# A change to a kernel

A Trainium2 kernel in raw Bass. Each change is traced through the code before it is run; then its result is given, and at the end why.

## The inputs

From the reference program:

~~~python
kernel_name = 'mk_conv_preact_d4_conv_nhwc192_r2_9f517b'
~~~

The reference program's inputs, by name, type and shape:

~~~text
x: float32 [4, 32, 32, 96]
L0_conv_in_proj_weight: float32 [384, 96]
L0_conv_out_proj_weight: float32 [96, 192]
L0_conv_x_proj_weight: float32 [4, 44, 192]
L0_conv_dt_projs_weight: float32 [4, 192, 12]
L0_conv_dt_projs_bias: float32 [4, 192]
L0_conv_A_logs: float32 [768, 16]
L0_conv_Ds: float32 [768]
L0_conv_out_norm_weight: float32 [192]
L0_conv_out_norm_bias: float32 [192]
L2_conv_in_proj_w: float32 [384, 96]
L2_conv_in_proj_b: float32 [384]
L2_conv_conv_w: float32 [192, 1, 3, 3]
L2_conv_conv_b: float32 [192]
L2_conv_x_proj_w: float32 [38, 192]
L2_conv_dt_proj_w: float32 [192, 6]
L2_conv_dt_proj_b: float32 [192]
L2_conv_A_log: float32 [192, 16]
L2_conv_Ds: float32 [192]
L2_conv_ln_g: float32 [192]
L2_conv_ln_b: float32 [192]
L2_conv_out_proj_w: float32 [96, 192]
L2_conv_out_proj_b: float32 [96]
L3_conv_in_proj_weight: float32 [384, 96]
L3_conv_out_proj_weight: float32 [96, 192]
L3_conv_x_proj_weight: float32 [4, 44, 192]
L3_conv_dt_projs_weight: float32 [4, 192, 12]
L3_conv_dt_projs_bias: float32 [4, 192]
L3_conv_A_logs: float32 [768, 16]
L3_conv_Ds: float32 [768]
L3_conv_out_norm_weight: float32 [192]
L3_conv_out_norm_bias: float32 [192]
~~~

## The kernel

This version passes the check below. Parts that the changes do not touch are left out, as marked.

~~~python
from contextlib import ExitStack, contextmanager
import concourse.bass as bass
from concourse import mybir
F32 = mybir.dt.float32
BF16 = mybir.dt.bfloat16
ALU = mybir.AluOpType
ACT = mybir.ActivationFunctionType
B, H, W, C = 4, 32, 32, 96
L = H * W
DI = 192
NS = 16
HALF = 512
BLK = 64
NBLK = DI // BLK
# ... lines 15 to 27 left out
def group_norm(nc, name, x_cm, g_cm, group_mean):
    with cleared(nc) as (ctx, sems):
        def sb(n, shape):
            return ctx.enter_context(nc.sbuf_tensor(f"{name}_{n}", shape, F32))
# ... lines 32 to 50 left out
        def _(dve):
# ... lines 52 to 63 left out
            chained(nc.vector.tensor_tensor(spread[:, :], mv[:, :, 0], mean[:, :], ALU.subtract))
            chained(nc.vector.tensor_tensor(spread[:, :], spread[:, :], spread[:, :], ALU.mult))
            chained(nc.vector.tensor_tensor(spread[:, :], spread[:, :], mv[:, :, 1], ALU.add))
            dve.wait_ge(vars_ready, 1)
            chained(nc.vector.tensor_scalar(vare[:, :], ps[:, 1, 0:B], GN_EPS, None, ALU.add))
# ... lines 69 to 71 left out
            chained(nc.vector.tensor_scalar(newton[:, :], newton[:, :], -0.5, 1.5, ALU.mult, ALU.add))
            chained(nc.vector.tensor_tensor(rstd[:, :], rstd[:, :], newton[:, :], ALU.mult))
            for b in range(B):
                chained(nc.vector.tensor_scalar(g_cm[:, b * L:(b + 1) * L], x_cm[:, b * L:(b + 1) * L],
                                                mean[:, b:b + 1], rstd[:, b:b + 1], ALU.subtract, ALU.mult))
# ... lines 77 to 97 left out
    def sb(self, n, shape):
        return self.ctx.enter_context(self.nc.sbuf_tensor(f"{self.name}_{n}", shape, F32))
def motif_layer(nc, x_cm, g_cm, ident, cols, ahead):
    with cleared(nc) as (ctx, sems):
        def sb(n, shape=(128, W, C)):
            return ctx.enter_context(nc.sbuf_tensor(f"motif_{n}", list(shape), F32))
# ... lines 104 to 140 left out
        def _(act):
# ... lines 142 to 146 left out
            for n, (t, rows, chans) in enumerate(maps):
# ... lines 148 to 151 left out
                nc.scalar.activation(r[:, rows, chans], t[:, rows, chans], ACT.Identity,
                                     bias=up[:, :]).then_inc(lifted, 1)
                act.wait_ge(lifted, n + 1)
                nc.scalar.activation(r[:, rows, chans], r[:, rows, chans], ACT.Identity,
                                     bias=down[:, :]).then_inc(rounded, 1)
        @block.sync
        def _(sp):
# ... lines 159 to 162 left out
            for w in ahead:
# ... lines 164 to 169 left out
        def _(dve):
# ... lines 171 to 179 left out
            def floored(n):
# ... lines 181 to 184 left out
                chained(nc.vector.tensor_tensor(d, r, d, ALU.subtract))
            nc.vector.memset(below[:, :, :], 0.0).then_inc(below_ready, 1)
            for w in ahead:
# ... lines 188 to 193 left out
            chained(nc.vector.tensor_scalar(own_by[:, :], even, -1.0, 5.0, ALU.mult, ALU.add))
# ... lines 195 to 204 left out
            chained(nc.vector.scalar_tensor_tensor(out=t, in0=right[inner], scalar=3.0, in1=diag[inner], op0=ALU.mult,
                                                   op1=ALU.add))
            chained(nc.vector.scalar_tensor_tensor(out=t, in0=own[inner], scalar=own_by[:, :], in1=t, op0=ALU.mult,
                                                   op1=ALU.add))
            chained(nc.vector.scalar_tensor_tensor(out=t, in0=cross[inner], scalar=even, in1=t, op0=ALU.mult, op1=ALU.add))
            chained(nc.vector.scalar_tensor_tensor(out=acc[inner], in0=f[inner], scalar=mask_by[:, :], in1=t, op0=ALU.mult,
                                                   op1=ALU.add))
# ... lines 212 to 219 left out
            def edge_sums(edge, view, own, right, diag, cross, base):
                for n, (pe_, po_) in enumerate(((right, own), (own, right), (diag, own), (own, diag), (cross, own))):
                    to = view(edge, n)
                    chained(nc.vector.scalar_tensor_tensor(out=to, in0=pe_, scalar=even, in1=base, op0=ALU.mult,
                                                           op1=ALU.add))
                    chained(nc.vector.scalar_tensor_tensor(out=to, in0=po_, scalar=odd, in1=to, op0=ALU.mult,
                                                           op1=ALU.add))
# ... lines 227 to 230 left out
            for k, n in enumerate((0, 1, 2, 1, 0, 3, 0, 1, 4)):
                ki, kj = divmod(k, 3)
                rows, chans = (slice(None), 5, slice(ki, ki + 2), slice(kj, kj + C - 2)), (slice(None), 5, slice(None), slice(kj, kj + 2))
                chained(nc.vector.tensor_tensor(edge_w[rows], edge_w[rows], edge_w[:, n, :, :][rows[0:1] + rows[2:]], ALU.add))
                chained(nc.vector.tensor_tensor(edge_c[chans], edge_c[chans], edge_c[:, n, :, :][chans[0:1] + chans[2:]],
                                                ALU.add))
            chained(nc.vector.tensor_copy(rim_w(acc), edge_w[:, 5, :, :].rearrange("p (a q) c -> p a q c", q=2)))
            chained(nc.vector.tensor_copy(rim_c(acc), edge_c[:, 5, :, :].rearrange("p w (a q) -> p w a q", q=2)))
            assert done[0] == motif_steps
            for k in range(banks_out):
                dve.wait_ge(back, k + 1)
                xs = x_v[:, :, k * back_bank:(k + 1) * back_bank].rearrange("p q w -> p w q")
                nc.vector.tensor_tensor(xs, xs, ps[0:C, k % 8, :].rearrange("p (w q) -> p w q", w=back_bank),
                                        ALU.add).then_inc(added, 1)
TURN_TILES = 2 * NP * NBLK
GROUPS = 2 * NP
DECAYS, STATES, READS = 3, 3, 2
ACT_LAG, DVE_LAG = 4, 3
SIDE = 64
FINISH = {("z", 0): (0, 1), ("z", 1): (2, 3), ("shift", 0): (12, 13), ("cent", 0): (14, 16), ("cent", 1): (18, 20),
          ("var", 0): (23, 25), ("out", 0): (27, 29)}
PREPARE = [{("u", 0): (5, 6), ("u", 1): (8, 9), ("bc", 0): (10, 11), ("dt", 0): (22, 24), ("dt", 1): (30, 31),
# ... lines 253 to 265 stand in the diff
FILL, FILL_FIRST = 1, 2
FILL_AFTER = {(("z", 1), 1): 4, (("var", 0), 1): 0, (("out", 0), 0): 0, (("out", 0), 1): 0, (("sum", 2), 1): 0,
              (("sum", 1), 0): 0}
COPY_BELOW, COPY_ABOVE = (1, 2, 3), ((13, 13, 14), (11, 11, 12))
def side_uses(r, finish):
    table = {**(FINISH if finish else {}), **PREPARE[r]}
    return sorted((t, key, i) for key, ts in table.items() for i, t in enumerate(ts))
HEAD_SIDES = side_uses(1, False)
TAIL_SIDES = [s for s in side_uses(0, True) if s[1] in FINISH]
class SideBank:
    def __init__(self):
        self.at = {(r, f): {(key, i): n for n, (_, key, i) in enumerate(side_uses(r, f))}
                   for r, f in ((0, False), (0, True), (1, False))}
        first, later, second = (len(self.at[k]) for k in ((0, False), (0, True), (1, False)))
        self.second, self.image = second, later + second
        self.first_image = len(HEAD_SIDES)
        self.later_images = self.first_image + first + second - self.image
    def base(self, b, r, first):
        if first:
            return self.first_image + (len(self.at[0, False]) if r else 0)
# ... lines 286 to 305 left out
               (w.w_dt[32:32 + rank, :, :], hbm["w_dt"][0:rank, :, :]),
               (w.w_dt[SIDE + 32:SIDE + 32 + rank, :, :], hbm["w_dt"][32:32 + rank, :, :])]
    return w
def cross_scan_layer(nc, name, x_cm, g_cm, ident, given, eps):
    DIRS, NT = 2, TURN_TILES
    NJ = DIRS * NBLK // 2
    bank = SideBank()
    with cleared(nc) as (ctx, sems):
        def sb(n, shape, dt=F32):
            return ctx.enter_context(nc.sbuf_tensor(f"{name}_{n}", shape, dt))
        def sem(n):
            sems.append(nc.alloc_semaphore(name=f"{name}_{n}"))
            return sems[-1]
        skip_sum = sb("skip_sum", [128, 2, 2])
        skip_diag = sb("skip_diag", [128, 2, 2, 128])
        w_ob_a = sb("w_ob_a", [128, C])
        w_ob_b = sb("w_ob_b", [BLK, C])
        fold = sb("fold", [128, BLK])
        mean_w = sb("mean_w", [128, 128])
        less_w = sb("less_w", [128, 128])
# ... lines 326 to 332 stand in the diff
        u = sb("u", [128, NJ, L])
        dbl = sb("dbl", [128, 2, L])
        sq_a, sq_b, gate_a, gate_b, y_a, y_b, more = (
            sb(n, [128, L]) for n in ("sq_a", "sq_b", "gate_a", "gate_b", "y_a", "y_b", "more"))
        e_of, l_of = (y_a, sq_a, gate_a), (y_b, sq_b, gate_b)
        delta = sb("delta", [128, NJ, L])
        du_01 = sb("du_01", [128, NJ - 1, L])
        du = [du_01[:, 0, :], du_01[:, 1, :], u[:, NJ - 1, :]]
        delta2 = sb("delta2", [128, DIRS * NBLK, L])
        du2 = sb("du2", [128, DIRS * NBLK, L])
        decay = sb("decay", [128, DECAYS - 1, L])
        state = sb("state", [128, STATES, L])
        read = sb("read", [128, READS, L])
        c_rows = sb("c_rows", [128, 2, L])
        b_rows = sb("b_rows", [128, 2, L])
        bc_dram = nc.dram_tensor(f"{name}_bc_dram", [2, DIRS, 2 * NS, L], F32, kind="Internal").ap()
        y_ps = ctx.enter_context(nc.psum_tensor(f"{name}_y_ps", [128, 3, HALF], F32))
        row_ps = ctx.enter_context(nc.psum_tensor(f"{name}_row_ps", [128, L], F32))
# ... lines 351 to 361 stand in the diff
        du2_in = [sem(f"du2_in{q}") for q in range(DIRS * NBLK)]
        c_in = [sem(f"c_in{d}") for d in range(2)]
        b_in = [sem(f"b_in{d}") for d in range(2)]
        PER_BLOCK = 16 * 2
        MULT0, SCAN0, SUM0, INJECT0, READY0 = NBLK + 1, DECAYS, READS, 1, 2
        class Turn:
            def __init__(self, b, r, first):
                self.b, self.r = b, r
                self.number = b * 2 + r
                self.finish = r == 0 and not first
                self.sides = side_uses(r, self.finish)
                self.table, self.base = bank.at[r, self.finish], bank.base(b, r, first)
                self.next = self.number + 1
                self.next_image = b if r == 0 else ((b + 1) % B)
                self.next_order = 1 - r
                self.done_image = b - 1 if self.finish else None
            def use(self, key, i):
                return self.table[key, i] + self.base
        class Head:
            next, next_image, next_order, done_image, finish = 0, 0, 0, None, False
            sides = HEAD_SIDES
            def use(self, key, i):
                return [(k, h) for _, k, h in HEAD_SIDES].index((key, i))
        class Tail:
            done_image, finish = B - 1, True
            sides = TAIL_SIDES
            base = bank.base(B, 0, False)
            def use(self, key, i):
                return self.base + [(k, h) for _, k, h in TAIL_SIDES].index((key, i))
        def over_turns(eng, turn):
            for r in range(2):
                turn(Turn(0, r, True))
            with eng.Fori(1, B) as b:
                for r in range(2):
                    turn(Turn(b, r, False))
        def wait_side(eng, n):
# ... lines 398 to 404 stand in the diff
                j, half = q // 2, q % 2
                rows = slice(half * BLK, half * BLK + BLK)
                if isinstance(n, int) and n == 0:
                    sp.wait_ge(sp_du, j + 1)
                else:
                    sp.wait_ge(delta_ready, n * NJ + j + 1)
                for side in range(2):
                    to = slice(side * BLK, side * BLK + BLK)
                    sp.dma_start(delta2[to, q, :], delta[rows, j, :]).then_inc(delta2_in[q], 16)
                    sp.dma_start(du2[to, q, :], du[j][rows, :]).then_inc(du2_in[q], 16)
            def store_bc(turn):
                wait_side(sp, turn.use(("bc", 0), 1))
                for d in range(DIRS):
                    sp.dma_start(bc_dram[turn.next_order, d, :, :],
                                 dbl[SIDE * d:SIDE * d + 2 * NS, turn.next_order, :]).then_inc(bc_stored, 16)
            def load_b(G, order, g):
                d, p = g // NP, g % NP
                sp.wait_ge(b_ready, G + 1)
                sp.wait_ge(injected_c, G + 1)
                for h in range(2):
# ... lines 425 to 456 left out
            store_bc(Head())
# ... lines 458 to 468 left out
        def _(pe):
# ... lines 470 to 472 left out
            pe.wait_ge(set_up, n_setup)
# ... lines 474 to 478 left out
            def side(turn, key, i):
# ... lines 480 to 484 left out
                elif kind == "bc":
# ... lines 486 to 488 left out
                elif kind == "dt":
                    wait_side(pe, turn.use(("bc", 0), 1))
                    parts = [(w_dt[:, turn.next_order, j * 128:(j + 1) * 128], dbl[:, turn.next_order, s])]
                elif kind == "sum":
                    pe.wait_ge(sp_relu, turn.next * NJ + j + 1)
                    parts = [(ident, e_of[j][:, s]), (minus_w[:, :], l_of[j][:, s]), (ident, delta[:, j, s])]
                elif kind == "z":
                    parts = [(w_z[:, j * 128:(j + 1) * 128], g_half(turn.done_image, 0, i))]
                elif kind == "shift":
                    pe.wait_ge(silued, 2 * turn.done_image + 2)
                    rows, parts = C, [(w_ob_a[:, :], gate_a[:, s]), (w_ob_b[:, :], gate_b[0:BLK, s])]
                elif kind == "cent":
# ... lines 501 to 505 left out
                elif kind == "var":
# ... lines 507 to 544 left out
            for _, key, i in HEAD_SIDES:
                side(Head(), key, i)
                keep_busy(y_ps[:, 2, :], FILL_AFTER.get((key, i), FILL))
            over_turns(pe, turn_of)
            pe.wait_ge(scanned, B * 2 * NT + SCAN0)
# ... lines 550 to 553 left out
        def _(act):
# ... lines 555 to 560 left out
            act.wait_ge(set_up, n_setup)
            def take(turn, key, i):
# ... lines 563 to 565 left out
                if kind == "u":
                    if not isinstance(turn, Head):
                        if j == 0:
                            act.wait_ge(sp_du, turn.next * NJ * 2 - NJ)
# ... lines 570 to 573 left out
                elif kind == "bc":
                    ins = nc.scalar.copy(dbl[:, turn.next_order, s], side_ps[:, :])
                elif kind == "dt":
                    if not isinstance(turn, Head) and i == 0:
                        for q in range(2 * j, 2 * j + 2):
                            act.wait_ge(delta2_in[q], turn.next * PER_BLOCK)
                    bias = dt_bias[:, turn.next_order, j:j + 1]
                    nc.scalar.activation(e_of[j][:, s], side_ps[:, :], ACT.Abs, bias=bias).then_inc(sp_abs, 1)
                    ins = nc.scalar.activation(delta[:, j, s], side_ps[:, :], ACT.Relu, bias=bias)
                elif kind == "sum":
                    if not isinstance(turn, Head):
                        act.wait_ge(sp_du, 2 * (turn.next * NJ + j) + i + 1 - NJ)
                    ins = nc.scalar.copy(delta[:, j, s], side_ps[:, :])
                    if i == 1:
                        ins.then_inc(delta_ready, 1)
                        act.wait_ge(delta_ready, turn.next * NJ + j + 1)
                        act.sem_inc(side_free, 1)
                        return
                elif kind == "z":
                    ins = nc.scalar.copy(gate_a[:, s] if j == 0 else gate_b[0:BLK, s], side_ps[0:(128, BLK)[j], :])
                elif kind == "cent":
                    if j == 1 and i == 0:
                        act.wait_ge(x_added, turn.done_image + 1)
                    act.wait_ge(gated, 4 * turn.done_image + 2 * j + i + 1)
                    to, r = ((sq_a, 128), (sq_b, BLK))[j]
                    ins = nc.scalar.activation(to[0:r, s], side_ps[0:r, :], ACT.Square)
                else:
                    ins = nc.scalar.activation(sq_a[:, s], side_ps[:, :], ACT.Ln, bias=eps_col[:, :])
                ins.then_inc(side_free, 1)
            def softplus(turn, kind, j):
                n = turn.next * NJ + j
                e, l = e_of[j], l_of[j]
                if kind == "exp":
                    act.wait_ge(sp_abs, 2 * n + 2)
                    nc.scalar.activation(e[:, :], e[:, :], ACT.Exp, scale=-1.0).then_inc(sp_exp, 1)
                elif kind == "log":
                    act.wait_ge(sp_exp, n + 1)
                    if j == 1 and turn.finish:
                        act.wait_ge(x_added, turn.done_image + 2)
                    nc.scalar.activation(l[:, :], e[:, :], ACT.Ln, bias=1.0).then_inc(sp_log, 1)
                elif kind == "one":
                    act.wait_ge(sp_exp, n + 1)
# ... lines 616 to 624 stand in the diff
            def silu(turn):
                wait_side(act, turn.use(("z", 1), 1))
                nc.scalar.activation(gate_a[:, :], gate_a[:, :], ACT.Silu).then_inc(silued, 1)
                nc.scalar.activation(gate_b[0:BLK, :], gate_b[0:BLK, :], ACT.Silu).then_inc(silued, 1)
                act.preload_act_table_set("natural_log_exp_and_others")
            def root(turn):
                wait_side(act, turn.use(("var", 0), 1))
                nc.scalar.activation(sq_a[:, :], sq_a[:, :], ACT.Exp, scale=-0.5).then_inc(rooted, 1)
            def take_y(image):
                act.wait_ge(y_added, (image + 1) * 2 * NT + SUM0)
                for i, s in halves():
                    for c, to in enumerate((y_a[0:BLK, s], y_a[BLK:128, s], y_b[0:BLK, s])):
                        nc.scalar.copy(to, y_ps[i * BLK:(i + 1) * BLK, c, :]).then_inc(y_out, 1)
                act.wait_ge(y_out, 6 * (image + 1))
                act.sem_inc(y_free, 1)
            def copy_b(number, G, g):
                act.wait_ge(b_in[g % 2], (number * (GROUPS // 2) + g // 2 + 1) * 32)
                act.wait_ge(scanned, (G - 1) * NBLK + 2 + SCAN0)
                nc.scalar.copy(row_ps[:, :], b_rows[:, g % 2, :]).then_inc(b_ready, 1)
            def turn_of(turn):
                o, number = turn.r, turn.number
                for t, (d, p, c) in enumerate(tiles):
                    if c == 1:
                        copy_b(number, number * GROUPS + p + NP * d, p + NP * d)
                    if p == 0:
                        act.wait_ge(delta2_in[d * NBLK + c], (number + 1) * PER_BLOCK)
                    act.wait_ge(scanned, number * NT + t - DECAYS + 1 + SCAN0)
                    g = t // NBLK
                    if c == 2:
                        act.wait_ge(scanned, number * NT + t - 1 + SCAN0)
                    to = work_ps if c == 2 else decay[:, c, :]
                    nc.scalar.activation(to[:, :], delta2[:, d * NBLK + c, :], ACT.Exp,
                                         scale=a_neg[:, o * 2 + d, c, p:p + 1]).then_inc(decay_ready, 1)
                    for at, key, i in turn.sides:
                        if at == t - ACT_LAG and key[0] in ACT_SIDES:
                            take(turn, key, i)
                    if turn.finish and t == Y_AT:
                        take_y(turn.done_image)
                    if turn.finish and t == SILU_AT:
                        silu(turn)
                    if turn.finish and t == RSTD_AT:
                        root(turn)
# ... lines 667 to 675 stand in the diff
                        softplus(Head(), kind, j)
                take(Head(), key, i)
            over_turns(act, turn_of)
            take_y(B - 1)
            for _, key, i in TAIL_SIDES:
                if key[0] in ACT_SIDES:
                    take(Tail(), key, i)
                if (key, i) == (("z", 1), 1):
                    silu(Tail())
                if (key, i) == (("var", 0), 1):
# ... lines 686 to 697 stand in the diff
                nc.gpsimd.tensor_tensor(xs, xs, sq_b[0:C, :], ALU.add).then_inc(x_added, 1)
            def inject_c(number, g):
                d, last = g // NP, NBLK - 1
                if g % NP == 0:
                    pool.wait_ge(du2_in[d * NBLK + last], (number + 1) * PER_BLOCK)
                pool.wait_ge(b_in[g % 2], (number * (GROUPS // 2) + g // 2 + 1) * 32)
                pool.wait_ge(multiplied, (number * GROUPS + g) * NBLK + MULT0)
                nc.gpsimd.tensor_tensor(state[:, last, :], du2[:, d * NBLK + last, :], b_rows[:, g % 2, :],
                                        ALU.mult).then_inc(injected_c, 1)
            def turn_of(turn):
                number = turn.number
                for t in range(NT):
                    g = t // NBLK
                    if t % NBLK == 0:
                        inject_c(number, g)
                    pool.wait_ge(scanned, number * NT + t + 1 + SCAN0)
                    if t % NBLK == 0:
                        pool.wait_ge(c_in[g % 2], (number * (GROUPS // 2) + g // 2 + 1) * 32)
                    pool.wait_ge(y_added, number * NT + t - READS + 1 + SUM0)
                    nc.gpsimd.tensor_tensor(read[:, t % READS, :], state[:, t % STATES, :], c_rows[:, g % 2, :],
# ... lines 718 to 734 stand in the diff
        def _(dve):
            for s, n in ((scanned, SCAN0), (multiplied, MULT0), (y_added, SUM0), (injected, INJECT0), (side_free, 1),
                         (y_free, 1), (x_added, 1), (b_ready, READY0), (injected_c, READY0)):
                for _ in range(n):
                    dve.sem_inc(s, 1)
            n = [0]
            def setup(ins):
                n[0] += 1
                ins.then_inc(set_up, 1)
# ... lines 744 to 750 stand in the diff
                setup(nc.vector.tensor_tensor(skip_sum[:, o, :], skip_w[:, o, 0, :], skip_w[:, o, 1, :], ALU.add))
            setup(nc.vector.tensor_scalar(w_ob_a[:, :], w_o_a[:, :], norm_w[:, 1, 0:1], None, ALU.mult))
            setup(nc.vector.tensor_scalar(w_ob_b[:, :], w_o_b[:, :], norm_w[0:BLK, 1, 1:2], None, ALU.mult))
            dve.wait_ge(set_up, n[0])
            setup(nc.vector.tensor_scalar(w_o_a[:, :], w_o_a[:, :], norm_w[:, 0, 0:1], None, ALU.mult))
            setup(nc.vector.tensor_scalar(w_o_b[:, :], w_o_b[:, :], norm_w[0:BLK, 0, 1:2], None, ALU.mult))
            for o in range(2):
                for j in range(2):
                    setup(nc.vector.tensor_scalar(skip_diag[:, o, j, :], ident, skip_sum[:, o, j:j + 1], None,
                                                  ALU.mult))
            setup(nc.vector.tensor_scalar(minus_w[:, :], ident, -1.0, None, ALU.mult))
            setup(nc.vector.tensor_tensor(cent_w[:, :], ident, less_w[:, :], ALU.add))
            assert n[0] == n_setup, n[0]
            def finish_side(turn, key, i):
                kind, j = key
                use, s = turn.use(key, i), slice(i * HALF, (i + 1) * HALF)
                done = turn.done_image
                if kind == "sum" and i == 0:
                    for q in range(2 * j, 2 * j + 2):
                        dve.wait_ge(du2_in[q], turn.next * PER_BLOCK)
                dve.wait_ge(side_ready, use + 1)
                if kind == "sum":
                    nc.vector.tensor_tensor(du[j][:, s], side_ps[:, :], u[:, j, s], ALU.mult).then_inc(sp_du, 1)
                    return
                if kind == "cent":
                    gate, r = ((gate_a, 128), (gate_b, BLK))[j]
                    nc.vector.tensor_tensor(gate[0:r, s], gate[0:r, s], side_ps[0:r, :], ALU.mult).then_inc(gated, 1)
                elif kind == "shift":
                    xs = x_cm[:, bass.ts(done, L)][:, s]
                    nc.vector.tensor_tensor(xs, xs, side_ps[0:C, :], ALU.add).then_inc(side_free, 1)
# ... lines 781 to 786 stand in the diff
                if p == 0:
                    dve.wait_ge(du2_in[d * NBLK + c], (number + 1) * PER_BLOCK)
                if c == 0:
                    dve.wait_ge(b_ready, number * GROUPS + g + 1 + READY0)
                to = row_ps if c == 1 else work_ps
                if c == 0:
                    dve.wait_ge(scanned, T + SCAN0)
                nc.vector.tensor_tensor(to[:, :], du2[:, d * NBLK + c, :], row_ps[:, :], ALU.mult).then_inc(injected, 1)
                dve.wait_ge(injected, (number * GROUPS + g) * 2 + c + 1 + INJECT0)
                return to
            def turn_of(turn):
                number = turn.number
                for t, (d, p, c) in enumerate(tiles):
                    T, g = number * NT + t, t // NBLK
                    for at, key, i in turn.sides:
                        if at == t - DVE_LAG and key[0] in ("sum", "cent", "shift", "out"):
                            finish_side(turn, key, i)
                    if c < 2:
                        by, fed = decay[:, c, :], inject_tile(number, t)
                    else:
                        by, fed = work_ps, state[:, c, :]
                        dve.wait_ge(injected_c, number * GROUPS + g + 1 + READY0)
                    dve.wait_ge(decay_ready, T + 1)
                    dve.wait_ge(multiplied, T - STATES + 1 + MULT0)
# ... lines 811 to 816 stand in the diff
                    finish_side(Tail(), key, i)
CONV_TILES = NP * NBLK
CONV_FINISH = {("z", 0): (2, 2), ("z", 1): (3,), ("shift", 0): (12, 12), ("cent", 0): (13, 14), ("cent", 1): (15,),
               ("var", 0): (17, 18), ("out", 0): (19, 20)}
CONV_PREPARE = {("u", 0): (0, 0), ("u", 1): (1, 1), ("conv", 1): (5,), ("bc", 0): (8,), ("dt", 0): (9, 10),
                ("dt", 1): (11,), ("sum", 0): (16, 16), ("sum", 1): (17,)}
CONV_TAPS = {5: (0, 1), 6: (2, 3), 7: (4, 5), 8: (6, 7), 9: (8,)}
CONV_ACT = {14: (("exp", 0),), 15: (("log", 0),), 16: (("one", 0), ("less", 0)), 17: (("exp", 1), ("log", 1)),
            18: (("one", 1), ("less", 1), ("relu", 0)), 19: (("relu", 1),)}
CONV_ACT_SIDES = ("u", "bc", "dt", "sum", "z", "cent", "var")
CONV_POOL = {14: ("gap", 0), 16: ("gap", 1), 18: ("du", 0), 19: ("du", 1)}
CONV_SILU_AT, CONV_RSTD_AT, CONV_Y_AT, CONV_ADD_AT, CONV_STORE = 11, 22, 3, 23, 4
class Stage:
    def __init__(self, number, before):
        self.number = number
        self.done = number - 1 if number > 0 else None
        self.next = number + 1 if number + 1 < B else None
        tables = [t for t, use in ((CONV_FINISH, self.done is not None), (CONV_PREPARE, self.next is not None)) if use]
        self.sides = sorted((t, key, i) for table in tables for key, ts in table.items() for i, t in enumerate(ts))
        self.index = {(key, i): before + n for n, (_, key, i) in enumerate(self.sides)}
# ... lines 837 to 876 left out
def conv_scan_layer(nc, name, x_cm, g_cm, ident, given, eps):
    NT, NJ, SLOTS = CONV_TILES, 2, NBLK + 1
# ... lines 879 to 883 left out
    with cleared(nc) as (ctx, sems):
        def sb(n, shape, dt=F32):
            return ctx.enter_context(nc.sbuf_tensor(f"{name}_{n}", shape, dt))
# ... lines 887 to 899 left out
        minus_col = sb("minus_col", [128, 1])
# ... lines 901 to 910 left out
        u, delta, du, e_of, l_of, gate, y = (pair(n) for n in ("u", "delta", "du", "e", "l", "gate", "y"))
        more = sb("more", [128, L])
        more_of = (more[:, :], more[:, 0:HALF])
# ... lines 914 to 926 left out
        (set_up, consts, side_ready, side_free, conved_s, u_ready, sp_abs, sp_exp, sp_log, sp_one,
         sp_less, sp_gap, sp_relu, sp_du, decay_ready, scanned, injected, b_ready,
         multiplied, y_added, bc_stored, b_in, y_free, y_out, rooted, silued, gated, x_added) = (
            sem(s) for s in (
                "set_up", "consts", "side_ready", "side_free", "conved", "u_ready", "sp_abs",
                "sp_exp", "sp_log", "sp_one", "sp_less", "sp_gap", "sp_relu", "sp_du", "decay_ready",
                "scanned", "injected", "b_ready", "multiplied", "y_added", "bc_stored", "b_in", "y_free", "y_out", "rooted",
# ... lines 934 to 947 left out
        n_setup = 4 + 1 + 2 + 2 + 2 + 2 + 9 + 2
        @block.sync
        def _(sp):
# ... lines 951 to 957 left out
            def copy_block(image, q):
                sp.wait_ge(sp_du, image * NJ + q // 2 + 1)
                was, last = divmod(image * NBLK + q - SLOTS, NBLK)
                if was >= 0:
                    sp.wait_ge(decay_ready, was * NT + NT - NBLK + last + 1)
                copy_rows(delta2, delta, image, q, delta2_in[q])
                if was >= 0:
                    sp.wait_ge(injected, was * NT + NT - NBLK + last + 1 + INJECT0)
# ... lines 966 to 969 left out
            def load_b(image, g):
                G = image * NP + g
                sp.wait_ge(b_ready, G + 1)
# ... lines 973 to 991 left out
            for turn in turns:
                for g in range(NP):
# ... lines 994 to 996 left out
                    elif turn.next is not None:
# ... lines 998 to 1007 left out
        def _(pe):
# ... lines 1009 to 1011 left out
            pe.wait_ge(set_up, n_setup)
            def g_half(image, s):
                return g_cm[:, bass.ts(image, L)][:, s]
            def side(stage, key, i):
# ... lines 1016 to 1022 left out
                elif kind == "conv":
# ... lines 1024 to 1027 left out
                elif kind == "bc":
# ... lines 1029 to 1032 left out
                elif kind == "dt":
# ... lines 1034 to 1039 left out
                elif kind == "sum":
                    pe.wait_ge(sp_relu, stage.next * NJ + j + 1)
                    parts = [(ident, e_of[j][:, s]), (minus_w[:, :], l_of[j][:, s]), (ident, delta[j][:, s])]
                elif kind == "z":
# ... lines 1044 to 1048 left out
                elif kind == "shift":
                    pe.wait_ge(silued, 2 * stage.done + 2)
                    rows, parts = C, [(w_ob_a[:, :], gate[0][:, s]), (w_ob_b[quarter(i), :], gate[1][quarter(i), :])]
                elif kind == "cent":
# ... lines 1053 to 1059 left out
                elif kind == "var":
# ... lines 1061 to 1101 left out
            pe.wait_ge(scanned, B * NT + SCAN0)
# ... lines 1103 to 1106 left out
        def _(act):
# ... lines 1108 to 1113 left out
            act.wait_ge(set_up, n_setup)
            def take(stage, key, i):
# ... lines 1116 to 1118 left out
                if kind == "u":
# ... lines 1120 to 1122 left out
                    ins = nc.scalar.activation(to[0:r, 1 + i * H // 2:1 + (i + 1) * H // 2, 1:W + 1],
                                               side_ps[0:r, :].rearrange("p (h w) -> p h w", w=W), ACT.Identity,
                                               bias=in_bias[j][0:r, 0, j:j + 1])
                elif kind == "bc":
# ... lines 1127 to 1129 left out
                elif kind == "dt":
# ... lines 1131 to 1133 left out
                    bias = dt_bias[j][:, j:j + 1]
                    nc.scalar.activation(e_of[j][:, s], side_ps[:, :], ACT.Abs, bias=bias).then_inc(sp_abs, 1)
                    ins = nc.scalar.activation(delta[j][:, s], side_ps[:, :], ACT.Relu, bias=bias)
                elif kind == "sum":
                    ins = nc.scalar.copy(delta[j][:, s], side_ps[:, :])
                elif kind == "z":
                    ins = nc.scalar.activation(gate[j][:, s], side_ps[:, :], ACT.Identity,
                                               bias=in_bias[j][:, 1, j:j + 1])
                elif kind == "cent":
# ... lines 1143 to 1147 left out
                else:
                    ins = nc.scalar.activation(sq_a[:, s], side_ps[:, :], ACT.Ln, bias=eps_col[:, :])
                ins.then_inc(side_free, 1)
            def softplus(stage, kind, j):
                n = stage.next * NJ + j
                e, l, m = e_of[j], l_of[j], more_of[j]
                if kind == "exp":
                    act.wait_ge(sp_abs, 3 * stage.next + 2 + j)
                    nc.scalar.activation(e[:, :], e[:, :], ACT.Exp, scale=-1.0).then_inc(sp_exp, 1)
                elif kind == "log":
                    act.wait_ge(sp_exp, n + 1)
                    nc.scalar.activation(l[:, :], e[:, :], ACT.Ln, bias=1.0).then_inc(sp_log, 1)
                elif kind == "one":
                    act.wait_ge(sp_exp, n + 1)
                    if n > 0:
                        act.wait_ge(sp_gap, n)
                    nc.scalar.activation(m, e[:, :], ACT.Identity, bias=1.0).then_inc(sp_one, 1)
                elif kind == "less":
                    act.wait_ge(sp_one, n + 1)
                    nc.scalar.activation(m, m, ACT.Identity, bias=minus_col[:, :]).then_inc(sp_less, 1)
                else:
                    act.wait_ge(sp_gap, n + 1)
                    nc.scalar.activation(l[:, :], l[:, :], ACT.Relu).then_inc(sp_relu, 1)
            def silu(stage):
# ... lines 1172 to 1175 left out
                if stage.next is not None:
                    n = stage.use(("conv", 1), 0)
                    act.wait_ge(side_ready, n + 1)
                    act.wait_ge(sp_du, stage.next * NJ)
                    nc.scalar.activation(u[1][:, :], side_ps[:, :], ACT.Silu, bias=conv_b[1][:, 1:2]).then_inc(u_ready, 1)
                    act.wait_ge(conved_s, (stage.next + 1) * 9)
                    nc.scalar.activation(u[0][:, :], conved[:, :], ACT.Silu, bias=conv_b[0][:, 0:1]).then_inc(u_ready, 1)
# ... lines 1183 to 1196 left out
            def copy_b(G):
                act.wait_ge(b_in, 32 * (G + 1))
                if G > 0:
                    act.wait_ge(scanned, (G - 1) * NBLK + 2 + SCAN0)
                nc.scalar.copy(b_ps[G % 2][:, :], b_rows[:, :]).then_inc(b_ready, 1)
            def after(stage, key, i):
                if key == ("u", 1) and i == 1 and stage is head:
                    silu(stage)
                if key == ("dt", 1) and stage is head:
                    for kind, j in (("exp", 0), ("log", 0), ("one", 0), ("less", 0), ("exp", 1), ("log", 1),
                                    ("relu", 0), ("one", 1), ("less", 1)):
                        softplus(stage, kind, j)
                if (key, i) == (("sum", 0), 1) and stage is head:
                    softplus(stage, "relu", 1)
# ... lines 1211 to 1218 left out
            for turn in turns:
                number = turn.number
                for t, (p, c) in enumerate(tiles):
# ... lines 1222 to 1225 left out
                    act.wait_ge(scanned, number * NT + t - DECAYS + 1 + SCAN0)
                    nc.scalar.activation(decay[:, t % DECAYS, :], delta2[:, slot(number, c), :], ACT.Exp,
                                         scale=a_neg[:, c, p:p + 1]).then_inc(decay_ready, 1)
# ... lines 1229 to 1246 left out
        def _(pool):
            def softplus(stage, kind, j):
                n = stage.next * NJ + j
                if kind == "gap":
                    pool.wait_ge(sp_log, n + 1)
                    pool.wait_ge(sp_less, n + 1)
                    l = l_of[j]
                    nc.gpsimd.tensor_tensor(l[:, :], more_of[j], l[:, :], ALU.subtract).then_inc(sp_gap, 1)
                else:
# ... lines 1256 to 1258 left out
                    nc.gpsimd.tensor_tensor(du[j][:, :], delta[j][:, :], u[j][:, :], ALU.mult).then_inc(sp_du, 1)
            def add_x(stage):
                wait_side(pool, stage.use(("out", 0), 1))
                xs = x_cm[:, bass.ts(stage.done, L)]
                nc.gpsimd.tensor_tensor(xs, xs, sq_b[0:C, :], ALU.add).then_inc(x_added, 1)
            for kind, j in (("gap", 0), ("gap", 1), ("du", 0), ("du", 1)):
                softplus(head, kind, j)
            for turn in turns:
                number = turn.number
                for t, (p, c) in enumerate(tiles):
                    pool.wait_ge(scanned, number * NT + t + 1 + SCAN0)
# ... lines 1270 to 1280 left out
        def _(dve):
            for s, n in ((scanned, SCAN0), (multiplied, MULT0), (y_added, SUM0), (injected, INJECT0), (side_free, 1),
                         (y_free, 1), (x_added, 1), (b_ready, 1)):
# ... lines 1284 to 1286 left out
            def setup(ins):
                n[0] += 1
                ins.then_inc(set_up, 1)
            setup(nc.vector.memset(mean_w[:, :], 1.0 / DI))
            setup(nc.vector.memset(less_w[:, :], -1.0 / DI))
            setup(nc.vector.memset(eps_col[:, :], eps))
            setup(nc.vector.memset(minus_col[:, :], -1.0))
            setup(nc.vector.memset(padded_a[:, :, :], 0.0))
            setup(nc.vector.memset(padded_b[:, :, :], 0.0))
            setup(nc.vector.tensor_tensor(fold[:, :], ident[:, 0:BLK], ident[:, BLK:128], ALU.add))
            dve.wait_ge(weights, 16 * len(loads))
            for k in range(9):
                setup(nc.vector.tensor_scalar(conv_diag[:, k, :], ident[0:BLK, 0:BLK], conv_w[0:BLK, 1, k:k + 1],
                                              None, ALU.mult))
            setup(nc.vector.tensor_scalar(w_ob_a[:, :], w_o_a[:, :], norm_w[0][:, 1, 0:1], None, ALU.mult))
            setup(nc.vector.tensor_scalar(w_ob_b[:, :], w_o_b[:, :], norm_w[1][:, 1, 1:2], None, ALU.mult))
            for j in range(2):
                setup(nc.vector.tensor_scalar(skip_diag[:, j, :], ident, skip_w[j][:, j:j + 1], None, ALU.mult))
            dve.wait_ge(set_up, n[0])
            setup(nc.vector.tensor_scalar(w_o_a[:, :], w_o_a[:, :], norm_w[0][:, 0, 0:1], None, ALU.mult))
            setup(nc.vector.tensor_scalar(w_o_b[:, :], w_o_b[:, :], norm_w[1][:, 0, 1:2], None, ALU.mult))
            setup(nc.vector.tensor_scalar(minus_w[:, :], ident, -1.0, None, ALU.mult))
            setup(nc.vector.tensor_tensor(cent_w[:, :], ident, less_w[:, :], ALU.add))
            assert n[0] == n_setup, n[0]
            dve.wait_ge(set_up, n_setup)
            def tap(image, k):
# ... lines 1313 to 1317 left out
                else:
                    dve.wait_ge(conved_s, image * 9 + k)
                    ins = nc.vector.scalar_tensor_tensor(out=acc, in0=src, scalar=wk, in1=acc, op0=ALU.mult, op1=ALU.add)
                ins.then_inc(conved_s, 1)
            def finish_side(stage, key, i):
# ... lines 1323 to 1327 left out
                elif kind == "shift":
                    xs = x_cm[:, bass.ts(stage.done, L)][:, s]
                    nc.vector.scalar_tensor_tensor(out=xs, in0=side_ps[0:C, :], scalar=out_bias[:, 0:1], in1=xs,
                                                   op0=ALU.add, op1=ALU.add).then_inc(side_free, 1)
# ... lines 1332 to 1334 left out
            def inject_tile(number, t):
# ... lines 1336 to 1340 left out
                if c == 0:
                    dve.wait_ge(b_ready, G + 2)
                to = row if c == 2 else b_ps[1 - G % 2]
                if c < 2:
                    dve.wait_ge(scanned, T + SCAN0)
                nc.vector.tensor_tensor(to[:, :], du2[:, slot(number, c), :], row[:, :], ALU.mult).then_inc(injected, 1)
# ... lines 1347 to 1350 left out
            for turn in turns:
                number = turn.number
                for t, (p, c) in enumerate(tiles):
# ... lines 1354 to 1363 left out
                    dve.wait_ge(injected, T + 1 + INJECT0)
                    dve.wait_ge(decay_ready, T + 1)
                    dve.wait_ge(multiplied, T - STATES + 1 + MULT0)
                    nc.vector.tensor_tensor_scan(state[:, t % STATES, :], decay[:, t % DECAYS, :], fed[:, :], 0.0,
                                                 ALU.mult, ALU.add).then_inc(scanned, 1)
# ... lines 1369 to 1373 left out
        def sb(n, shape):
            return ctx.enter_context(nc.sbuf_tensor(n, shape, F32))
# ... lines 1376 to 1420 left out
def _ssm_arrays(np, n, in_w, out_w, xp, dtw, dtb, a_logs, ds, norm_w, norm_b, orders, dirs):
# ... lines 1422 to 1440 left out
    bias = np.zeros((orders, 128 * nj), np.float32)
    for o in range(orders):
        for d, k in enumerate(ks[o]):
            w_dt[32 * d:32 * d + rank, o, d * DI:(d + 1) * DI] = dtw[k].T
            bias[o, d * DI:(d + 1) * DI] = dtb[k]
    r["w_dt"] = w_dt
    r["dt_bias"] = bias.reshape(orders, nj, 128).transpose(2, 0, 1)
# ... lines 1448 to 1489 left out
~~~

## The check

Each version is built for the chip and then run in the instruction-level simulator with its race detector on. The run must end, and the outputs must be finite and agree with the reference within bounds. A version can fail by a data race, a semaphore race, a deadlock, NaN or inf, wrong values, a read of memory that it has not written, or a refusal by the build. The simulator fills memory that was never written with NaN and refuses most reads of bytes that still belong to an earlier tile.

## Change 1, to the kernel above

~~~diff
--- before.py
+++ after.py
@@ -253,13 +253,13 @@
             ("dt", 2): (32, 33), ("sum", 0): (34, 35), ("u", 2): (36, 37), ("sum", 1): (39, 40), ("sum", 2): (42, 43)},
            {("u", 0): (4, 5), ("u", 1): (7, 8), ("bc", 0): (10, 11), ("dt", 0): (14, 16), ("dt", 1): (18, 20),
             ("dt", 2): (22, 24), ("u", 2): (26, 27), ("sum", 0): (28, 29), ("sum", 1): (31, 32), ("sum", 2): (36, 37)}]
-ACT_SOFTPLUS = [{("exp", 0): 28, ("log", 0): 29, ("one", 0): 30, ("less", 0): 31, ("relu", 0): 33, ("exp", 1): 36,
-                 ("log", 1): 37, ("one", 1): 38, ("less", 1): 39, ("exp", 2): 39, ("log", 2): 40, ("relu", 1): 41,
-                 ("one", 2): 41, ("less", 2): 42, ("relu", 2): 44},
-                {("exp", 0): 21, ("log", 0): 22, ("one", 0): 23, ("less", 0): 24, ("relu", 0): 26, ("exp", 1): 27,
-                 ("log", 1): 28, ("one", 1): 29, ("less", 1): 30, ("relu", 1): 32, ("exp", 2): 33, ("log", 2): 34,
-                 ("one", 2): 35, ("less", 2): 36, ("relu", 2): 38}]
-POOL_GAP = [{29: 0, 36: 1, 39: 2}, {22: 0, 28: 1, 34: 2}]
+ACT_SOFTPLUS = [{("exp", 0): 28, ("log", 0): 29, ("one", 0): 30, ("relu", 0): 33, ("exp", 1): 36,
+                 ("log", 1): 37, ("one", 1): 38, ("exp", 2): 39, ("log", 2): 40, ("relu", 1): 41,
+                 ("one", 2): 41, ("relu", 2): 44},
+                {("exp", 0): 21, ("log", 0): 22, ("one", 0): 23, ("relu", 0): 26, ("exp", 1): 27,
+                 ("log", 1): 28, ("one", 1): 29, ("relu", 1): 32, ("exp", 2): 33, ("log", 2): 34,
+                 ("one", 2): 35, ("relu", 2): 38}]
+DVE_GAP = [{29: 0, 36: 1, 39: 2}, {22: 0, 28: 1, 34: 2}]
 ACT_SIDES = ("u", "bc", "dt", "sum", "z", "cent", "var")
 SILU_AT, RSTD_AT, Y_AT, ADD_AT = 10, 29, 3, 33
 SKIP_AT = (1, 2, 3)
@@ -326,7 +326,6 @@
         cent_w = sb("cent_w", [128, 128])
         minus_w = sb("minus_w", [128, 128])
         eps_col = sb("eps_col", [128, 1])
-        minus_col = sb("minus_col", [128, 1])
         w_u, w_z, w_bc_a, w_bc_b, w_dt = given.w_u, given.w_z, given.w_bc_a, given.w_bc_b, given.w_dt
         dt_bias, a_neg, skip_w, norm_w = given.dt_bias, given.a_neg, given.skip_w, given.norm_w
         w_o_a, w_o_b, loads, weights = given.w_o_a, given.w_o_b, given.loads, given.loaded
@@ -351,11 +350,11 @@
         work_ps = ctx.enter_context(nc.psum_tensor(f"{name}_work_ps", [128, L], F32))
         side_ps = ctx.enter_context(nc.psum_tensor(f"{name}_side_ps", [128, HALF], F32))
         (set_up, consts, side_ready, side_free, sp_abs, sp_exp, sp_log, sp_one,
-         sp_less, sp_gap, sp_relu, sp_du, delta_ready, decay_ready, scanned, injected, injected_c, b_ready,
+         sp_gap, sp_relu, sp_du, delta_ready, decay_ready, scanned, injected, injected_c, b_ready,
          multiplied, y_added, bc_stored, y_free, y_out, rooted, silued, gated, x_added) = (
             sem(s) for s in (
                 "set_up", "consts", "side_ready", "side_free", "sp_abs", "sp_exp", "sp_log",
-                "sp_one", "sp_less", "sp_gap", "sp_relu", "sp_du", "delta_ready", "decay_ready",
+                "sp_one", "sp_gap", "sp_relu", "sp_du", "delta_ready", "decay_ready",
                 "scanned", "injected", "injected_c", "b_ready", "multiplied", "y_added", "bc_stored", "y_free", "y_out", "rooted",
                 "silued", "gated", "x_added"))
         delta2_in = [sem(f"delta2_in{q}") for q in range(DIRS * NBLK)]
@@ -398,7 +397,7 @@
             eng.wait_ge(side_free, n + 2)
         block = ctx.enter_context(nc.Block())
         tiles = [(d, p, c) for d in range(DIRS) for p in range(NP) for c in range(NBLK)]
-        n_setup = 4 + 1 + 2 + 4 + 4 + 2
+        n_setup = 3 + 1 + 2 + 4 + 4 + 2
         @block.sync
         def _(sp):
             def copy_block(n, q):
@@ -616,9 +615,6 @@
                     if j > 0 or not isinstance(turn, Head):
                         act.wait_ge(sp_gap, n)
                     nc.scalar.activation(more[:, :], e[:, :], ACT.Identity, bias=1.0).then_inc(sp_one, 1)
-                elif kind == "less":
-                    act.wait_ge(sp_one, n + 1)
-                    nc.scalar.activation(more[:, :], more[:, :], ACT.Identity, bias=minus_col[:, :]).then_inc(sp_less, 1)
                 else:
                     act.wait_ge(sp_gap, n + 1)
                     nc.scalar.activation(l[:, :], l[:, :], ACT.Relu).then_inc(sp_relu, 1)
@@ -667,9 +663,8 @@
                     for (kind, j), at in ACT_SOFTPLUS[o].items():
                         if at == t:
                             softplus(turn, kind, j)
-            ahead = {0: (("exp", 0), ("log", 0), ("one", 0), ("less", 0), ("exp", 1), ("log", 1), ("relu", 0), ("one", 1),
-                         ("less", 1)),
-                     1: (("exp", 2), ("log", 2), ("relu", 1), ("one", 2), ("less", 2)), 2: (("relu", 2),)}
+            ahead = {0: (("exp", 0), ("log", 0), ("one", 0), ("exp", 1), ("log", 1), ("relu", 0), ("one", 1)),
+                     1: (("exp", 2), ("log", 2), ("relu", 1), ("one", 2)), 2: (("relu", 2),)}
             for _, key, i in HEAD_SIDES:
                 if key[0] == "sum" and i == 0:
                     for kind, j in ahead[key[1]]:
@@ -686,12 +681,6 @@
                     root(Tail())
         @block.gpsimd
         def _(pool):
-            def gap(turn, j):
-                n = turn.next * NJ + j
-                pool.wait_ge(sp_log, n + 1)
-                pool.wait_ge(sp_less, n + 1)
-                l = l_of[j]
-                nc.gpsimd.tensor_tensor(l[:, :], more[:, :], l[:, :], ALU.subtract).then_inc(sp_gap, 1)
             def add_x(turn):
                 wait_side(pool, turn.use(("out", 0), 1))
                 xs = x_cm[:, bass.ts(turn.done_image, L)]
@@ -718,17 +707,11 @@
                                             ALU.mult).then_inc(multiplied, 1)
                     if turn.finish and t == ADD_AT:
                         add_x(turn)
-                    if t in POOL_GAP[turn.r]:
-                        gap(turn, POOL_GAP[turn.r][t])
             def form_du(j):
                 wait_side(pool, Head().use(("sum", j), 1))
                 nc.gpsimd.tensor_tensor(du[j], delta[:, j, :], u[:, j, :], ALU.mult).then_inc(sp_du, 1)
-            gap(Head(), 0)
-            gap(Head(), 1)
-            form_du(0)
-            gap(Head(), 2)
-            form_du(1)
-            form_du(2)
+            for j in range(NJ):
+                form_du(j)
             over_turns(pool, turn_of)
             add_x(Tail())
         @block.vector
@@ -744,7 +727,6 @@
             setup(nc.vector.memset(mean_w[:, :], 1.0 / DI))
             setup(nc.vector.memset(less_w[:, :], -1.0 / DI))
             setup(nc.vector.memset(eps_col[:, :], eps))
-            setup(nc.vector.memset(minus_col[:, :], -1.0))
             setup(nc.vector.tensor_tensor(fold[:, :], ident[:, 0:BLK], ident[:, BLK:128], ALU.add))
             dve.wait_ge(weights, 16 * len(loads))
             for o in range(2):
@@ -781,6 +763,13 @@
                 else:
                     dve.wait_ge(rooted, done + 1)
                     nc.vector.tensor_tensor(sq_b[0:C, s], sq_a[0:C, s], side_ps[0:C, :], ALU.mult).then_inc(side_free, 1)
+            def gap(turn, j):
+                n = turn.next * NJ + j
+                dve.wait_ge(sp_log, n + 1)
+                dve.wait_ge(sp_one, n + 1)
+                l = l_of[j]
+                nc.vector.scalar_tensor_tensor(out=l[:, :], in0=more[:, :], scalar=-1.0, in1=l[:, :], op0=ALU.add,
+                                               op1=ALU.subtract).then_inc(sp_gap, 1)
             def inject_tile(number, t):
                 T, (d, p, c) = number * NT + t, tiles[t]
                 g = t // NBLK
@@ -811,6 +800,10 @@
                     way = slice(None, None, 1 if d == 0 else -1)
                     nc.vector.tensor_tensor_scan(state[:, c, way], by[:, way], fed[:, way], 0.0, ALU.mult,
                                                  ALU.add).then_inc(scanned, 1)
+                    if t in DVE_GAP[turn.r]:
+                        gap(turn, DVE_GAP[turn.r][t])
+            for j in range(NJ):
+                gap(Head(), j)
             over_turns(dve, turn_of)
             for _, key, i in TAIL_SIDES:
                 if key[0] in ("cent", "shift", "out"):
~~~

### Trace

1. Hunks in order.
 - Softplus tables: the "less" entries are dropped and `POOL_GAP` becomes `DVE_GAP` with the same numbers, {29: 0, 36: 1, 39: 2} and {22: 0, 28: 1, 34: 2}.
 - `minus_col` buffer [128, 1] dropped.
 - Semaphore `sp_less` dropped.
 - `n_setup` first term goes from 4 to 3.
 - ACT "less" branch dropped (it wrote `more`).
 - `ahead` lists lose "less".
 - Pool's `gap` removed, with its waits on `sp_log` and `sp_less`.
 - Pool's turn call removed; its head becomes three `form_du`.
 - minus_col memset removed.
 - DVE `gap` added: reads `more` and `l_of[j]`, writes `l_of[j]`, waits `sp_log` and `sp_one`, increments `sp_gap`.
 - DVE calls it after the scan of a tile, and three times for the Head before `over_turns`.

2. Setup count. The memsets left are mean_w, less_w and eps_col, which is 3; the fold is 1, and the later terms are untouched. The assert and the `act.wait_ge(set_up, n_setup)` lines use the same name, so the count agrees. `minus_col` in `conv_scan_layer` is a separate tensor with its own memset.

3. Arithmetic. Previously `more` became e+1, then minus 1, then `more - l`. Now (more + (-1.0)) - l is computed in fp32, and the Trainium skill states that VectorE computes in FP32 internally. The operands are two SBUF tensors starting at partition 0 and an immediate, so the two-quadrant hazard does not arise. The value is preserved.

4. Does anything still overwrite `more` or `l` too early? "one" waits `sp_gap` >= n before writing `more`, and "relu" waits `sp_gap` >= n+1 before touching `l`. `gap` waits `sp_log` n+1 and `sp_one` n+1. The reads and writes are ordered by semaphores whichever engine runs the gap.

5. Head. ACT issues exp 0, log 0, one 0, exp 1, log 1, relu 0 (waits `sp_gap` 1), one 1 (waits `sp_gap` 1). DVE gap 0 needs `sp_log` 1 and `sp_one` 1, both available; gap 1 then needs 2 and 2. Next ACT takes sum 0, whose `sp_du` wait is skipped for Head, then runs exp 2, log 2, relu 1, one 2 (waits `sp_gap` 2). DVE gap 2 follows. `form_du(j)` on Pool waits only for side releases from ACT. No DVE work past gap 2 is needed, so the head ends with `sp_gap` = 3, `sp_one` = 3 and `sp_du` = 3, with NJ = 2 * 3 // 2 = 3.

6. Turn 0 (r = 0, next = 1, not finish), first gap. DVE runs the scan of t = 29, then gap(0) with n = 3, needing `sp_log` 4 and `sp_one` 4. ACT issues log 0 at t = 29 and one 0 at t = 30. Can ACT reach t = 30 with DVE parked after scan 29? At t = 30, c = 0, and the wait is scanned >= 30 - 3 + 1 + 3 = 31. After scan 29 the count is 3 + 30 = 33, so it passes. Sides taken at ACT t = 29 and t = 30 have at = 25 and 26, and PREPARE[0] has no entry there. Nothing at this gap requires later DVE work.

7. Second gap, t = 36, n = 1 * 3 + 1 = 4. DVE waits `sp_log` >= 5 and `sp_one` >= 5. `sp_one` stands at 4 (three from the head, one from one 0), so the fifth increment is ("one", 1), which `ACT_SOFTPLUS[0]` puts at ACT t = 38. Does ACT reach the softplus of t = 38 while DVE is parked?
 - t = 37: scanned >= 37 - 3 + 1 + 3 = 38, and DVE has reached 3 + 37 = 40. The side at 33 is dt 2, half 1, read by ACT itself from PE. log 1's `x_added` wait applies only when `turn.finish`. This trip passes.
 - t = 38: c = 2, so scanned >= 38 - 1 + 3 = 40, exactly met. The decay is issued.
 - Still at t = 38, before any softplus call, the loop over `turn.sides` runs: `if at == t - ACT_LAG` gives at = 34, and ("sum", 0) is (34, 35), with "sum" in `ACT_SIDES`. So take(turn, ("sum", 0), 0) is executed.

8. What does that take wait for? `act.wait_ge(sp_du, 2 * (turn.next * NJ + j) + i + 1 - NJ)` = 2 * 3 + 0 + 1 - 3 = 4. `sp_du` is 3 after the head's `form_du` calls. The other incrementer is DVE's `finish_side` for "sum": `nc.vector.tensor_tensor(du[j][:, s], side_ps[:, :], u[:, j, s], ALU.mult).then_inc(sp_du, 1)`. In the DVE turn it runs when `at == t - DVE_LAG`; with at = 34 and DVE_LAG = 3 that is t = 37.

9. Could DVE run that before the gap? Its queue places scan 36, then gap(turn, 1) under `if t in DVE_GAP[turn.r]`, then the t = 37 trip with finish_side(("sum", 0), 0). The skill says VectorE's queue is strict FIFO, so the t = 37 work does not overtake. Likewise ACT, strict FIFO too, holds "one" of t = 38 behind the take's wait. The cycle is: DVE gap 1 needs `sp_one` 5; ACT one 1 stands behind `sp_du` >= 4; `sp_du` 4 comes from DVE after gap 1.

10. Could Pool supply the missing `sp_du`? Pool's only increments are the three `form_du` calls before `over_turns`, already counted. PE does not increment it in the printed lines. The old version had no such cycle: the gap sat on Pool at t = 36, so DVE went on to t = 37 and issued the sum product while Pool waited. STATES = 3 let the scan proceed because Pool had already multiplied tile 36.

11. Does an earlier fault come first? Steps 2 to 6 show none: the build's asserts hold, the operands are legal and the order on `more` and `l` is kept. The stop is in turn 0 at tile 36 and does not depend on timing, since every count is fixed by program order. The forecast is a deadlock: DVE, ACT and then PE and Pool stand still in the first cross-scan turn.

Verdict before the run: it deadlocks (chance of passing: 3 in 100).

### Result

The version deadlocked.

~~~text
DeadlockException: Deadlock detected!
simulate(): machine quiescent with 42 timeline(s) still parked — deadlock:
  core 0 I-1332: parked on SemWait { wait: SyncWait { sync_type: semaphore, id: 107, ant_name: Some("L0_side_free"), wait_mode: sem_ge_imm, wait_value: Some(34), wait_reg: None }, receive_overhead_ns: 29 }
  core 0 I-2821: parked on SemWait { wait: SyncWait { sync_type: semaphore, id: 114, ant_name: Some("L0_sp_du"), wait_mode: sem_ge_imm, wait_value: Some(4), wait_reg: None }, receive_overhead_ns: 8 }
  core 0 I-331: parked on SemWait { wait: SyncWait { sync_type: semaphore, id: 121, ant_name: Some("L0_multiplied"), wait_mode: sem_ge_imm, wait_value: Some(43), wait_reg: None }, receive_overhead_ns: 0 }
[cut]
~~~

## Trying a fix

Steps 7 to 9 found this: the parked wait for `L0_sp_du` at 4 is ACT's take of ("sum", 0), and `L0_side_free` at 34 is the release of that same half. The printed message is cut. Gap 1 must follow DVE's product at tile 37.

~~~diff
--- before.py
+++ after.py
@@ -260,5 +260,5 @@
                  ("log", 1): 28, ("one", 1): 29, ("relu", 1): 32, ("exp", 2): 33, ("log", 2): 34,
                  ("one", 2): 35, ("relu", 2): 38}]
-DVE_GAP = [{29: 0, 36: 1, 39: 2}, {22: 0, 28: 1, 34: 2}]
+DVE_GAP = [{29: 0, 37: 1, 39: 2}, {22: 0, 28: 1, 34: 2}]
 ACT_SIDES = ("u", "bc", "dt", "sum", "z", "cent", "var")
 SILU_AT, RSTD_AT, Y_AT, ADD_AT = 10, 29, 3, 33
~~~

At tile 37 DVE forms the product before `gap`, so `sp_du` reaches 4 and ACT at tile 38 issues ("one", 1). Gap 2 at 39 needs ACT at 41, which asks for scan 39 and no later product. In the other order, gap 2 at 34 follows the product of ("sum", 1) at 34. No count or space changes. Left-out waits of PE and SP, or a race that the deadlock hid, remain the risk. Chance of passing: 88 in 100.

The patched version passed the check.

The run confirms that the patch cures the fault; the patched version was not run on a chip. Gap 1 stays on DVE one tile later, and nothing of the change is given up. Entries 39 and 34 passed as they were. "Gap 1 must follow DVE's product at tile 37" is true only while ("one", 1) stays at 38: moving that entry to 37, with the gap left at 36, also breaks the cycle by the printed lines (not run).

## Why change 1 failed

The rule is in the code: each engine works through its queue in order, and each wait is for a count, so a wait may not stand ahead of work on its own queue that the awaited engine needs first. In the starting kernel Pool ran the gap, which left DVE free to go on to t = 37. The Trainium skill gives ScalarE and VectorE strict FIFO queues, so a chip would hang too (not run).

The trace in hindsight. Steps 7 to 9 decided it, and the parked `sp_du` wait confirms the figure of step 8. Step 10 asks for more than is needed in an aside: the scan proceeded "because Pool had already multiplied tile 36". DVE's t = 37 wait is `multiplied` >= 37 - 3 + 1 + 4 = 39, reached once tile 34 is multiplied (4 + 35); and the sum product is issued before that wait in the trip anyway. Step 10's remark on PE covers printed lines only; the parked wait settles that no unseen increment supplied the missing count. The patched version passes with the gap one tile later, as step 9's order of the queue implies.

To carry over. When work moves to another engine's in-order queue, check for each wait it brings whether the awaited engine must first pass a wait that only later work on the new queue can satisfy, counting semaphore values at that exact trip.
